# Three-layer graph attention network with linear attention and routed experts

A Trainium2 kernel in raw Bass, and a series of changes to it. Each change is traced through the code, then its result is given.

The 6250 nodes are split into 49 tiles of 128, and the edges that enter a tile are worked in slots of 512 (`SLOT = CH * P`). For each slot the tensor engine spreads destination terms into `uv_p`, the vector engine adds gathered source rows in `logits`, the scalar engine takes exponentials in `weigh`, and the vector engine builds `msg` and the selection matrix `sel`, which the tensor engine multiplies into `acc`. Each of these three engines runs `pairs` once per tile with five hooks, `after(0)` to `after(4)`, where other work is slotted in: layer 0 accumulates a linear-attention context in `bank[6]` and `bank[7]`, layer 1 applies it to the queries kept in `qT_d`, and layer 2 runs the routed experts. The engines are separate instruction streams, ordered only by semaphore counts, such as `uv_ready`, `logit_ready`, `ex_ready` and `agg_done` per slot or `mix_free` and `kq_ready` per tile, and by drains.

## The inputs

The reference program's inputs, by name, type and shape:

~~~text
x: float32 [6250, 256]
src: int32 [200000]
dst: int32 [200000]
L0_gnn_W: float32 [3, 256, 256]
L0_gnn_al: float32 [3, 8, 32]
L0_gnn_ar: float32 [3, 8, 32]
L0_gnn_b: float32 [3, 256]
L0_mix_Wq: float32 [256, 256]
L0_mix_Wkv: float32 [512, 256]
L0_mix_Wproj: float32 [256, 256]
L0_mix_bproj: float32 [256]
L0_ffn_gamma: float32 [256]
L0_ffn_beta: float32 [256]
L0_ffn_Wr: float32 [256, 8]
L0_ffn_br: float32 [8]
L0_ffn_W1: float32 [8, 256, 512]
L0_ffn_b1: float32 [8, 512]
L0_ffn_W2: float32 [8, 512, 256]
L0_ffn_b2: float32 [8, 256]
~~~

## The kernel

This version passes the check below. Parts that the changes do not touch are left out, as marked.

~~~python
import numpy as np
import concourse.bass as bass
from concourse import mybir
from contextlib import ExitStack
F32 = mybir.dt.float32
BF16 = mybir.dt.bfloat16
I32 = mybir.dt.int32
U32 = mybir.dt.uint32
U16 = mybir.dt.uint16
ALU = mybir.AluOpType
ACT = mybir.ActivationFunctionType
AX = mybir.AxisListType
P = 128
N = 6250
E = 200000
C = 256
H = 8
D = C // H
LAYERS = 3
NT = -(-N // P)
NP = NT * P
CH = 4
SLOT = CH * P
RING = 4
LISTS = 2 * RING
BATCH = 4
LEAST = 5
CTL = 11
BLK = P + P // D
THIRD = 21846
CELL = 64
SHIFT = (SLOT // CELL).bit_length() - 1
CELLS = 32
EP = CELLS * CELL * P
NO_NODE = 65535
SLOTS_MAX = EP // SLOT + LISTS
TOTAL_MAX = NT * SLOTS_MAX
ROUNDS = TOTAL_MAX // P + 9
BIG = 4096
EXT = C + 3 * H
MSG = H * (D + 1)
ROW = MSG + 2 * H
UV = 2 * H
PARTS = 3
EXPERTS = 8
HID = 512
HB = HID // P
SLOPE = 0.2
LEAK = 0.01
EPS = 1e-5
R_LOGIT, R_MAX, R_INDEX, R_D, R_T, R_W12, R_W = 0, 8, 16, 24, 28, 32, 40
SAFE = 60.0
LOW = -1e30
K_ID, K_IOTA, K_BASE, K_VALID, K_CELL, K_CINV, K_TRI, K_LAST, K_MASK, K_ONE, K_NODE = (
# ... lines 55 to 57 left out
K_PREV = K_NODE + NT + 1
K_NEXT = K_PREV + NT
K_ALL = K_NEXT + NT
# ... lines 61 to 78 left out
def build(nc, a, out):
    es = ExitStack()
    with es:
        def sb(name, shape, dt=F32):
            return es.enter_context(nc.sbuf_tensor(name, shape, dt))
        def sem(name):
            return es.enter_context(nc.semaphore(name))
        table = [nc.dram_tensor(f"table{l}", (NP, ROW), F32).ap() for l in range(LAYERS)]
        xnT_d = nc.dram_tensor("xnT_d", (NT, P, C), F32).ap()
        qT_d = nc.dram_tensor("qT_d", (NT, P, C), F32).ap()
        ctl_d = nc.dram_tensor("ctl_d", (NT, CTL), I32).ap()
        row_lists = nc.dram_tensor("row_lists", (ROUNDS * P * SLOT * 2,), I32).ap()
        dst_lists = nc.dram_tensor("dst_lists", (ROUNDS * P * SLOT,), U16).ap()
        dst16_d = nc.dram_tensor("dst16_d", (EP,), U16).ap()
# ... lines 93 to 164 left out
        def by_head(x):
            return x.rearrange("p (h d) -> p h d", h=H)
        bank = [es.enter_context(nc.psum_tensor(f"bank{i}", [P, 512], F32)) for i in range(8)]
# ... lines 168 to 214 left out
        ROWS = [[16 * (NT // 2 + 2), 16 * (NT // 2 + 1)]] + [[16 * (NT + 1), 0]] * (LAYERS - 1)
        LATE = 6
        AHEAD = LISTS
        block = es.enter_context(nc.Block())
        def tile_slots(eng, T, columns=(3, 9)):
            row = ctl[0:1, bass.ds(T, 1), columns[0]:columns[1]].rearrange("a b c -> a (b c)")
            _, values = nc.values_load_multi_w_load_instructions(row, engines=[eng.engine], min_val=0, max_val=TOTAL_MAX)
            return values
        def tile_loads(eng, T):
            row = ctl[0:1, bass.ds(T, 1), 0:5].rearrange("a b c -> a (b c)")
            _, values = nc.values_load_multi_w_load_instructions(row, engines=[eng.engine], min_val=0, max_val=EP - SLOT)
            return values
        def ring_rounds(eng):
            return eng.value_load(ctl[0:1, 0:1, 10:11].rearrange("a b c -> a (b c)"), min_val=NT // LISTS, max_val=TOTAL_MAX // LISTS)
        def exact_asked(eng, l):
            eng.wait_ge(ctl_in, 16)
            eng.wait_ge(span_ready, l + 1)
            return eng.value_load(span_flag, min_val=0, max_val=1)
        @block.sync
        def _(sp):
# ... lines 235 to 266 left out
            for l in range(LAYERS):
                def edges_of(g, start, first):
                    return nc.s_assert_within(start + (g - first) * SLOT, 0, EP - SLOT,
                                              skip_runtime_bounds_check_because="a tile's slots end inside the padding")
# ... lines 271 to 294 left out
                if l == 0:
# ... lines 296 to 298 left out
                    for dst, src in ((w1[:, :, :, :], a["W1"].rearrange("e (k p) h -> p e k h", p=P)),
                                     (w2[:, :, :, :], a["W2"].rearrange("e (k p) c -> p e k c", p=P)),
                                     (b1[:], a["b1"]), (b2[:], a["b2"]), (gb[:], a["gb"]),
                                     (wr[:], a["Wr"].rearrange("(k p) c -> p k c", p=P))):
                        sp.dma_start(dst, src).then_inc(experts_in, 16)
                with sp.Fori(2 if l == 0 else 1, LISTS // BATCH * rounds + 1) as b:
                    sp.wait_ge(slot_done[l], BATCH * b + (BATCH - 1))
# ... lines 306 to 323 left out
            def keep_destinations(i, j):
                pool.dma_start(dst_lists[bass.ds((4 * i + j) * (P * SLOT), P * SLOT)].rearrange("(p w) -> p w", p=P), dstb[:, j, :]).then_inc(rows_kept, 16)
            def keep_rows(i, j):
                pool.wait_ge(rows_whole, pool.snap(4 * i + (j + 3)))
                pool.sem_inc(turn_taken, 1)
                pool.dma_start(row_lists[bass.ds((4 * i + j) * (P * SLOT * 2), P * SLOT * 2)].rearrange("(p w) -> p w", p=P),
                               kept_rows[:, j, :].bitcast(I32)).then_inc(rows_kept, 16)
# ... lines 331 to 342 left out
                def gather_row(m, r, c, s_done):
                    pool.indirect_dma_start(gat[:, r, c, :], None, table[l],
                                            bass.IndirectOffsetOnAxis(meta[:, m, c, 0:1].bitcast(U32), 0)
                                            ).then_inc(s_done, 16)
                def announce(r, turn):
                    pool.wait_ge(slot_in[l][r], 16 * CH * turn)
                    pool.sem_inc(gathered[l], 1)
# ... lines 350 to 377 left out
        def _(act):
            def row_copy(T, b, l, turn, psum):
# ... lines 380 to 382 left out
                act.activation(hrow[:, b, MSG:ROW], psum[:, C:C + UV], ACT.Copy)
                act.activation(eler[:, bass.ds(T, 1), :].rearrange("p a c -> p (a c)"), psum[:, C:EXT], ACT.Copy).then_inc(hp_free[l], 1)
            for b in range(2):
                act.sem_inc(row_out[0][b], 16)
# ... lines 387 to 389 left out
            def deviations(T, count, turn):
                act.wait_ge(var_ready, turn)
                act.activation(rstd[:, bass.ds(T, count)], rstd[:, bass.ds(T, count)], ACT.Sqrt).then_inc(std_ready, 1)
            deviations(0, 3, 1)
            def first_copy(T, b, turn):
                act.wait_ge(xT_out[b], 16 * turn)
                act.wait_ge(xT_psum, T + 1)
                act.activation(xT[:, b, :, :].rearrange("p a b -> p (a b)"), first_tp[b][:, 0:C], ACT.Copy).then_inc(xT_ready, 1)
            first_copy(0, 0, 1)
            def first_pair(i):
                first_copy(2 * i + 1, 1, i + 1)
                row_copy(2 * i, 0, 0, i + 1, first_hp[0])
                first_copy(2 * i + 2, 0, i + 2)
                row_copy(2 * i + 1, 1, 0, i + 1, first_hp[1])
# ... lines 404 to 410 left out
            def deviation(T):
                act.wait_ge(f_var, T + 1)
                act.activation(deviate, deviate, ACT.Sqrt).then_inc(f_std, 1)
# ... lines 414 to 419 left out
            def to_features(T):
                act.wait_ge(f_tp, T + 1)
                for c in range(2):
                    act.activation(xT[:, 0, c, :], tp[:, c * P:(c + 1) * P], ACT.Identity,
                                   bias=gb[:, 2 + c:3 + c], scale=gb[:, c:c + 1]).then_inc(f_xT, 1)
            def router_tanh(T):
                act.wait_ge(f_d, T + 1)
                act.activation(rt[:, R_T:R_T + 1], rt[:, R_D:R_D + 1], ACT.Tanh, scale=0.5).then_inc(f_t, 1)
            def weights_copy(T):
                act.wait_ge(f_wT_p, T + 1)
                act.activation(wT, hp[0:EXPERTS, P:2 * P], ACT.Copy).then_inc(f_wT, 1)
            def store_tile(T):
                act.wait_ge(f_acc, T + 1)
                act.wait_ge(f_out, 16 * (T + 2))
                act.dma_start(out[bass.ds(T * P, P), :], yacc[:, bass.ds(T % 2, 1), :].rearrange("p a c -> p (a c)")
                              ).then_inc(f_out, 16)
            for l in range(LAYERS):
# ... lines 437 to 439 left out
                if l == 0:
                    act.sem_inc(q_out, 16)
                act.wait_ge(ctl_in, 16)
                def warm_exp():
                    act.drain()
                    act.activation(warm[:, 1:2], warm[:, 0:1], ACT.Exp)
                def weigh(n):
                    act.wait_ge(logit_ready[l], n)
                    act.activation(ex_p, lg[:], ACT.Exp).then_inc(ex_ready[l], 1)
                def turned(T):
                    act.wait_ge(xoT_psum[l], T + 1)
                    act.activation(xT[:, 0, :, :].rearrange("p a b -> p (a b)"), tp[:, 0:C], ACT.Copy).then_inc(xoT_ready[l], 1)
                def next_rows(T):
                    row_copy(T, 0, l + 1, T + 1, hp)
                    act.drain()
                    act.dma_start(table[l + 1][bass.ds(T * P, P), :], hrow[:, 0, :]).then_inc(row_out[l + 1][0], 16)
                def pairs(T, after):
                    shift, first, end1, end2, last, _ = tile_slots(act, T)
                    n0, n1, n2, n3 = (act.snap(v + shift) for v in (first, end1, end2, last))
                    weigh(n0)
                    after(0)
                    with act.Fori(n0 + 1, n1) as n:
                        weigh(n)
                    after(1)
                    with act.Fori(n1, n2) as n:
                        weigh(n)
                    after(2)
                    with act.Fori(n2, n3) as n:
                        weigh(n)
                    after(3)
                    weigh(n3)
                    after(4)
                def store_queries(T):
                    act.wait_ge(kq_ready, T + 1)
                    act.dma_start(qT_d[bass.ds(T, 1), :, :].rearrange("a p c -> (a p) c"), kq[:, C:2 * C]).then_inc(q_out, 16)
                def tile(T, previous):
                    def after(part):
                        if part == 1 and previous is not None:
                            turned(previous)
                            if l == 0:
                                store_queries(previous)
                        if part == 3 and l == 0:
                            act.wait_ge(mix_psum, T + 1)
                            act.wait_ge(mix_free, T + 1)
                            act.activation(vx[:, 0:C], bank[5][:, C:2 * C], ACT.Copy)
                            act.activation(neg[:, 0:C], bank[5][:, 0:C], ACT.Relu, scale=-1.0)
                            act.activation(neg[:, C:2 * C], q_psum, ACT.Relu, scale=-1.0)
                            load_input((T + 1) % NT)
                            act.drain()
                            act.activation(epos, neg, ACT.Exp, scale=-1.0).then_inc(exp_ready, 1)
                        if part == 2:
                            if previous is not None:
                                next_rows(previous)
                            if l == 1:
                                act.wait_ge(at_psum, T + 1)
                                load_queries((T + 1) % NT)
                        if part == 3 and l == 1:
                            act.wait_ge(atT_psum, T + 1)
                            act.activation(ats, bank[7][:, 0:C], ACT.Copy).then_inc(ats_ready, 1)
                    pairs(T, after)
                def experts(part, T, following, done, paired):
                    if part == 0 and T is not None:
                        gelu(T, 0)
                        gelu(T, 1)
                    if part == 1:
                        if done is not None:
                            store_tile(done)
                        if T is not None:
                            router_tanh(T)
                        if T is not None:
                            gelu(T, 2)
                            gelu(T, 3)
                        if following is not None:
                            deviation(following)
                    if part == 2 and T is not None:
                        gelu(T, 4)
                        gelu(T, 5)
                    if part == 3 and T is not None:
                        weights_copy(T)
                        gelu(T, 6)
                        gelu(T, 7)
                    if part == 4 and following is not None:
                        to_features(following)
                    if paired:
                        warm_exp()
                def last_tile(T, expert, following, done):
                    pairs(T, lambda part: experts(part, expert, following, done, True))
                def load_input(T):
                    act.dma_start(xnTs.rearrange("p b n -> p (b n)"),
                                  xnT_d[bass.ds(T, 1), :, :].rearrange("a p c -> (a p) c")).then_inc(xnT_in, 16)
                def load_queries(T):
                    act.dma_start(qTs.rearrange("p b n -> p (b n)"),
                                  qT_d[bass.ds(T, 1), :, :].rearrange("a p c -> (a p) c")).then_inc(qT_in, 16)
                if l == 0:
                    act.activation(warm[:, 0:1], zb[:, 0:1], ACT.Copy)
                    act.drain()
                    act.activation(warm[:, 1:2], warm[:, 0:1], ACT.Exp)
                    load_input(0)
                if l == 1:
                    load_queries(0)
                if l + 1 < LAYERS:
                    tile(0, None)
                    with act.Fori(1, NT) as T:
                        tile(T, T - 1)
                    turned(NT - 1)
                    if l == 0:
                        store_queries(NT - 1)
                    next_rows(NT - 1)
                    act.wait_ge(xnT_in if l == 0 else qT_in, 16 * (NT + 1))
                else:
                    act.wait_ge(experts_in, 16 * LATE)
                    act.sem_inc(f_out, 16)
                    act.sem_inc(f_out, 16)
                    warm_exp()
                    last_tile(0, None, None, None)
                    last_tile(1, None, 0, None)
# ... lines 556 to 558 left out
                    for part in range(5):
                        experts(part, NT - 2, NT - 1, NT - 3, False)
                    for part in range(5):
                        experts(part, NT - 1, None, NT - 2, False)
                    store_tile(NT - 1)
                if l == 0:
                    act.wait_ge(q_out, 16 * (NT + 1))
        @block.vector
        def _(dve):
            dve_v = nc.vector
            def res_tile(T):
                return res[:, bass.ds(T, 1), :].rearrange("p a c -> p (a c)")
            dve.wait_ge(k_in, 16)
            dve.wait_ge(d_in, 16)
            lo, hi = small[:, 0:CELLS], small[:, 32:32 + CELLS]
            dve_v.tensor_reduce(lo, dcell, AX.X, ALU.min)
            dve_v.tensor_reduce(hi, dcell, AX.X, ALU.max)
            top = small[:, 64:64 + NT]
            dve_v.tensor_scalar(top, base[:, 0:NT], float(P - 1), None, ALU.add)
            dve.drain()
            NC = NT * CELLS
# ... lines 580 to 675 left out
            for src, at in ((albc, C), (arbc, C + UV)):
# ... lines 677 to 680 left out
                dve.drain()
            dve_v.tensor_scalar(wflat[:, :, C + H:C + UV], wflat[:, :, C:C + H], SLOPE, None, ALU.mult).then_inc(ext_ready, 1)
            dve.sem_inc(rows_whole, 2)
            dve.wait_ge(ctl_in, 16)
# ... lines 685 to 697 left out
            def find_lists(b, j):
                dve_v.tensor_scalar(below, iota[0:NT, :], begins, None, ALU.is_ge)
                dve.drain()
                dve_v.scalar_tensor_tensor(covers, iota[0:NT, :], ends, below, ALU.is_le, ALU.mult).then_inc(mask_ready, 1)
                dve.drain()
                dve_v.tensor_scalar(small[0:NT, 2:4], small[0:NT, 2:4], -float(P), None, ALU.add)
# ... lines 704 to 712 left out
            def real_rows(j):
                dve_v.tensor_copy(kept_rows[:, j, :], kept_rows[:, j, :].bitcast(I32)).then_inc(rows_real, 1)
# ... lines 715 to 740 left out
            def inverse(T, count, turn):
                dve.wait_ge(std_ready, turn)
                dve.sem_inc(turn_taken, 1)
                dve_v.reciprocal(rstd[:, bass.ds(T, count)], rstd[:, bass.ds(T, count)])
                dve.drain()
            def first(T, b):
                dve.wait_ge(xn_free, T + 1)
                dve_v.tensor_scalar(xn[:, b, :], res_tile(T), mv[:, bass.ds(T, 1), 0:1].rearrange("p a b -> p (a b)"),
                                    rstd[:, bass.ds(T, 1)], ALU.subtract, ALU.mult).then_inc(xn_ready, 1)
# ... lines 750 to 760 left out
            def normalise(T):
                dve.wait_ge(f_std, T + 1)
                dve_v.reciprocal(deviate, deviate)
                dve.drain()
                dve_v.tensor_scalar(xn[:, 1, :], res_tile(T), bag[:, 0, 0:1], deviate, ALU.subtract, ALU.mult).then_inc(f_xn, 1)
# ... lines 766 to 788 left out
            def out_tile(T):
                return yacc[:, bass.ds(T % 2, 1), :].rearrange("p a c -> p (a c)")
            def gather_expert(T, e):
# ... lines 792 to 794 left out
                dve_v.scalar_tensor_tensor(out_tile(T), y_psum[e % 2][:, 0:C], rt[:, R_W + e:R_W + e + 1],
                                           res_tile(T) if e == 0 else out_tile(T), ALU.mult, ALU.add).then_inc(f_yd, 1)
                dve.drain()
            def finish_tile(T):
# ... lines 799 to 803 left out
            def experts(part, T, following):
                if part == 0 and T is not None:
                    largest_two(T)
                if part == 1 and T is not None:
                    weights(T)
                    gather_expert(T, 0)
                    gather_expert(T, 1)
                if part == 2:
                    if following is not None:
                        normalise(following)
                    if T is not None:
                        gather_expert(T, 2)
                        gather_expert(T, 3)
                if part == 3 and T is not None:
                    gather_expert(T, 4)
                    gather_expert(T, 5)
                if part == 4 and T is not None:
                    gather_expert(T, 6)
# ... lines 822 to 848 left out
            def reference_logits(l):
# ... lines 850 to 898 left out
                dve_v.tensor_copy(part[2], rest).then_inc(uvb_ready, 1)
            dve_v.memset(uvb[:, NT, :, :], 0.0)
            for l in range(LAYERS):
                dve.wait_ge(hp_free[l], NT + (2 if l == 0 else 1))
                if l == 0:
                    dve.wait_ge(lists_kept, 1)
# ... lines 905 to 913 left out
                if l == 0:
                    dve.wait_ge(late_in, 16 * LATE)
                    dve_v.tensor_tensor(b_bc[:, 2, :], b_bc[:, 2, :], bproj[:], ALU.add)
                def selectT(g, T, done):
                    dve.wait_ge(list_ready[l], g)
                    dve_v.tensor_scalar(selT[:], dstb[:, bass.ds(g % LISTS, 1), :].rearrange("p a e -> p (a e)"),
                                        node[:, bass.ds(T, 1)], None, ALU.is_equal).then_inc(done, 1)
                selectT(1, 0, selT_first)
                def rows_of(g):
                    return gat[:, bass.ds(g % RING, 1), :, :].rearrange("p a c w -> p (a c) w")
                def logits(T, g, n, g_next, T_next, opening=False):
                    dve.wait_ge(uv_ready[l], n)
                    dve_v.tensor_reduce(lg2[:], uv_p[:, 0:CH * PARTS * UV].rearrange("p (c k w) -> p c w k", k=PARTS, w=UV), AX.X, ALU.add)
                    dve.drain()
                    if opening:
                        dve_v.tensor_scalar(iota_t[:], iota, base[:, bass.ds(T, 1)], None, ALU.add)
                    dve.wait_ge(gathered[l], g)
                    dve_v.tensor_tensor(lg2[:], rows_of(g)[:, :, MSG:ROW], lg2[:], ALU.add)
                    dve.drain()
                    dve_v.tensor_tensor(lg[:], lg2[:, :, 0:H], lg2[:, :, H:UV], ALU.max).then_inc(logit_ready[l], 1)
                    selectT(g_next, T_next, selT_ready[l])
                def messages(g, n):
                    dve.wait_ge(ex_ready[l], n)
                    dve_v.scalar_tensor_tensor(
                        msg[:, bass.ds(n % 2, 1), :, :].rearrange("p a c (h d) -> p (a c) h d", h=H),
                        ex_p.unsqueeze(3).to_broadcast([P, CH, H, D + 1]), 1.0,
                        rows_of(g)[:, :, 0:MSG].rearrange("p c (h d) -> p c h d", h=H), ALU.min, ALU.mult)
                def select(g, n, done):
                    dve.wait_ge(agg_done[l], n)
                    dve_v.tensor_tensor(sel[:], iota_t[:].unsqueeze(1).to_broadcast([P, CH, P]),
                                        meta[:, bass.ds(g % LISTS, 1), :, 1:2].rearrange("p a c w -> p (a c) w").to_broadcast([P, CH, P]),
                                        ALU.is_equal).then_inc(done, 1)
                xo = xn[:, 0, :]
                def divide(T, n_next):
                    dve.wait_ge(agg_done[l], n_next)
                    dve_v.tensor_scalar(rec[:], by_head(acc[:, 0:MSG])[:, :, D], 1e-37, None, ALU.max)
                    dve.drain()
                    dve_v.reciprocal(rec[:], rec[:])
                    dve.drain()
                    dve_v.tensor_tensor(by_head(xo), by_head(acc[:, 0:MSG])[:, :, 0:D],
                                        rec[:].unsqueeze(2).to_broadcast([P, H, D]), ALU.mult).then_inc(acc_free[l], 1)
                def activate(T):
# ... lines 956 to 958 left out
                    if l + 1 < LAYERS:
                        dve_v.scalar_tensor_tensor(xo, xo, LEAK, xo, ALU.mult, ALU.max).then_inc(xo_ready[l], 1)
                    else:
                        dve_v.tensor_tensor(res_tile(T), res_tile(T), xo, ALU.add)
                        dve.drain()
# ... lines 964 to 967 left out
                        dve_v.tensor_scalar(deviate, bag[:, 0, 1:2], 1.0 + EPS, EPS * EPS, ALU.mult, ALU.add).then_inc(f_var, 1)
                def pairs(T, previous, after):
                    shift, first = tile_slots(dve, T, (3, 5))
                    n_first = dve.snap(first + shift)
                    logits(T, first, n_first, first + 1, T, True)
                    messages(first, n_first)
                    if l + 1 < LAYERS:
                        end1, end2, last, g_next, unshared = tile_slots(dve, T, (5, 10))
                    if previous is not None:
                        divide(previous, n_first)
                    select(first, n_first, tile_first[l])
                    if l + 1 == LAYERS:
                        end1, end2, last, g_next, unshared = tile_slots(dve, T, (5, 10))
                    if previous is not None:
                        if l + 1 < LAYERS:
                            activate(previous)
                        else:
                            dve.drain()
                        dve.sem_inc(turn_taken, 1)
                        with dve.Fori(unshared, first + 2):
                            dve.sem_inc(slot_done[l], 1)
                    else:
                        dve.drain()
                        dve.sem_inc(slot_done[l], 1)
                    after(0)
                    for part, (begin, end) in enumerate(((first + 1, end1), (end1, end2), (end2, last))):
                        with dve.Fori(begin, end) as g:
                            n = dve.snap(g + shift)
                            logits(T, g, n, g + 1, T)
                            messages(g, n)
                            select(g, n, slot_done[l])
                        after(1 + part)
                    n_last = dve.snap(last + shift)
                    logits(T, last, n_last, g_next, T + 1)
                    messages(last, n_last)
                    select(last, n_last, tile_last[l])
                    after(4)
                def attend(T):
                    at_p = bank[5][:, 0:2 * BLK].rearrange("p (b n) -> p b n", b=2)
                    dve.wait_ge(at_psum, T + 1)
                    dve_v.tensor_scalar(den, at_p[:, :, P:BLK], 1e-6, None, ALU.max)
                    dve.drain()
                    dve_v.reciprocal(den, den)
                    dve.drain()
                    dve_v.tensor_tensor(att.rearrange("p (b h d) -> p b h d", b=2, d=D), at_p[:, :, 0:P].rearrange("p b (h d) -> p b h d", d=D),
                                        den.unsqueeze(3).to_broadcast([P, 2, P // D, D]), ALU.mult).then_inc(at_ready, 1)
                def attended(T):
                    dve.wait_ge(o_psum, T + 1)
                    dve_v.tensor_tensor(res_tile(T), res_tile(T), bank[6][:, 0:C], ALU.add).then_inc(o_free, 1)
                def tile(T, previous):
                    def after(part):
                        if l == 0 and part == 4:
                            dve.wait_ge(mix_free, T + 1)
                            dve.wait_ge(q_out, 16 * (T + 1))
                            dve.wait_ge(exp_ready, T + 1)
                            dve_v.tensor_copy(vx[:, C:C + 1], valid[:, bass.ds(T, 1)])
                            dve_v.scalar_tensor_tensor(kq[:, 0:C], bank[5][:, 0:C], 0.0, epos[:, 0:C], ALU.max, ALU.add)
                            dve_v.scalar_tensor_tensor(kq[:, C:2 * C], q_psum, 0.0, epos[:, C:2 * C], ALU.max, ALU.add).then_inc(kq_ready, 1)
                        if l == 1 and part == 1 and previous is not None:
                            attended(previous)
                        if l == 1 and part == 2:
                            attend(T)
                    pairs(T, previous, after)
                if l + 1 < LAYERS:
                    tile(0, None)
                    with dve.Fori(1, NT) as T:
                        tile(T, T - 1)
                    shift, _, _, _, last, _ = tile_slots(dve, NT - 1)
                    divide(NT - 1, dve.snap(last + shift + 1))
                    activate(NT - 1)
                    if l == 1:
                        attended(NT - 1)
                else:
                    dve.wait_ge(experts_in, 16 * LATE)
                    dve.sem_inc(f_yd, 2)
                    def last_tile(T, expert, following, done):
                        def after(part):
                            if part == 0 and done is not None:
                                finish_tile(done)
                            experts(part, expert, following)
                            if part == 1 and following is not None:
                                activate(following)
                        pairs(T, following, after)
# ... lines 1051 to 1065 left out
                if l == 0:
                    dve.wait_ge(ctx_done, 1)
                    mask = kc[:, K_MASK:K_MASK + P]
                    for b in range(2):
                        dve_v.tensor_tensor(ctxk[:, b, 0:P], bank[6 + b][:, b * P:(b + 1) * P], mask, ALU.mult)
                        dve_v.tensor_scalar(ctxk[:, b, P:BLK], mask.rearrange("p (h d) -> p h d", d=D)[:, :, 0], bank[6 + b][:, C:C + 1], None, ALU.mult)
                    dve.drain()
                    dve.sem_inc(ctx_ready, 1)
        @block.tensor
        def _(pe):
# ... lines 1076 to 1078 left out
            pe.matmul(tp[0:NT, 0:P], fl[:, 0, :], ident, start=True, stop=True)
            pe.matmul(tp[0:NT, P:2 * P], fl[:, 1, :], ident, start=True, stop=True).then_inc(flagsT_ready, 1)
            pe.wait_ge(ranges_ready, 1)
            pe.matmul(tp[0:NT, 258:259], kc[0:NT, K_PREV:K_PREV + NT], small[0:NT, 238:239], start=True, stop=True).then_inc(prev_ready, 1)
            pe.wait_ge(slots_ready, 1)
            held = small[0:NT, 239:242]
            pe.matmul(tp[0:NT, 260:263], kc[0:NT, K_TRI:K_TRI + NT], held, start=True, stop=True)
            pe.matmul(tp[0:NT, 263:266], ones[0:NT, 0:NT], held, start=True, stop=True)
            pe.matmul(tp[0:NT, 266:269], kc[0:NT, K_NEXT:K_NEXT + NT], held, start=True, stop=True).then_inc(sums_ready, 1)
            pe.wait_ge(ctl_ready, 1)
            pe.wait_ge(ext_ready, 1)
# ... lines 1090 to 1092 left out
            with pe.Fori(0, (ring_rounds(pe) + 65) // 64) as i:
                for j in range(4):
                    pe.wait_ge(mask_ready, pe.snap(4 * i + (j + 1)))
                    pe.matmul(tp[:, 272:274], sel[0:NT, 0, :], small[0:NT, 0:2], start=True, stop=True).then_inc(offset_ready, 1)
                for j in range(4):
                    pe.wait_ge(rows_real, pe.snap(4 * i + (j + 1)))
# ... lines 1099 to 1103 left out
            def project(T, l, b, hp, s_before=None):
                pe.wait_ge(hp_free[l], T + 1)
                for k in range(2):
                    last = pe.matmul(hp[:, 0:EXT], xT[:, b, k, :], wext[:, l, k, :], start=(k == 0), stop=(k == 1))
                    if k == 0 and s_before is not None:
                        last.then_inc(s_before, 1)
                last.then_inc(h_done[l], 1)
            def turn_tile(src, s_done, tp=tp):
                pe.transpose(tp[:, 0:P], src[:, 0:P], ident)
                pe.transpose(tp[:, P:2 * P], src[:, P:C], ident).then_inc(s_done, 1)
            def first(T, b):
                pe.wait_ge(xn_ready, T + 2)
                turn_tile(xn[:, 1 - b, :], xT_psum, first_tp[1 - b])
                pe.wait_ge(xT_ready, T + 1)
                project(T, 0, b, first_hp[b], xn_free)
# ... lines 1119 to 1125 left out
            def zeros(dst, start, stop):
                return pe.matmul(dst, zb[:, 0:P], zb[:, 0:dst.shape[1]], start=start, stop=stop)
            def turn_next(T):
                pe.wait_ge(f_xn, T + 1)
                turn_tile(xn[:, 1, :], f_tp)
# ... lines 1131 to 1135 left out
            def turn_weights(T):
                pe.wait_ge(f_w, T + 1)
                pe.matmul(hp[0:EXPERTS, P:2 * P], rt[:, R_W:R_W + EXPERTS], ident, start=True, stop=True).then_inc(f_wT_p, 1)
            def up(e):
                for k in range(HB):
# ... lines 1141 to 1159 left out
            def experts(part, T, following):
                if part == 0 and T is not None:
                    up(2)
                    down(T, 1)
                    up(3)
                if part in (1, 2) and T is not None:
                    down(T, 2 * part)
                    up(2 * part + 2)
                    if part == 2:
                        turn_weights(T)
                    down(T, 2 * part + 1)
                    up(2 * part + 3)
                if part == 3 and T is not None:
                    down(T, 6)
                    down(T, 7)
                if part == 3 and following is not None:
                    if T is not None:
                        pe.wait_ge(f_wT, T + 1)
                    turn_next(following)
            for l in range(LAYERS):
                pe.wait_ge(extremes, l + 1)
                pe.matmul(tp[0:2 * H, 0:P], small[:, 0:2 * H], ident, start=True, stop=True).then_inc(extremesT, 1)
                pe.wait_ge(spread, l + 1)
                pe.matmul(tp[:, 0:2 * H], ones[0:2 * H, :], small[0:2 * H, 32:48], start=True, stop=True).then_inc(spread_done, 1)
                def prepare(T):
                    for c in range(CH):
                        last = pe.matmul(uv_p[:, c * PARTS * UV:(c + 1) * PARTS * UV], selT[:, c * P:(c + 1) * P],
                                         uvb[:, bass.ds(T, 1), :, :].rearrange("p a k w -> p (a k w)"), start=True, stop=True)
                    last.then_inc(uv_ready[l], 1)
                def prepare_next(m, T):
                    pe.wait_ge(selT_ready[l], m)
                    prepare(T)
                with pe.If(exact_asked(pe, l) > 0), pe.Fori(0, NT) as T:
                    pe.wait_ge(seg_max[l], T + 1)
                    for h in range(H):
                        last = pe.transpose(bank[6 + h // 4][:, (h % 4) * P:(h % 4 + 1) * P], seg[:, h, :], ident)
                    last.then_inc(seg_turned[l], 1)
                pe.wait_ge(uvb_ready, l + 1)
                if l == 0:
                    pe.wait_ge(late_in, 16 * LATE)
                    pe.sem_inc(mix_free, 1)
                    for b in range(2):
                        zeros(bank[6 + b][:, 0:C + 1], True, False)
                pe.wait_ge(selT_first, l + 1)
                prepare(0)
                def aggregate(m, opens=False, closes=False):
                    for c in range(CH):
                        last = pe.matmul(acc[:, 0:MSG], sel[:, c, :], msg[:, bass.ds(m % 2, 1), c, :].rearrange("p a m -> p (a m)"),
                                         start=opens and c == 0, stop=closes and c + 1 == CH)
                    last.then_inc(agg_done[l], 1)
                def pairs(T, after, opening=None):
                    shift, first = tile_slots(pe, T, (3, 5))
                    m0 = pe.snap(first + AHEAD)
                    n0 = pe.snap(m0 + shift)
                    if opening is not None:
                        begin_experts(opening)
                    prepare_next(n0, T)
                    m1, m2, m3 = (pe.snap(v + AHEAD) for v in tile_slots(pe, T, (5, 8)))
                    pe.wait_ge(acc_free[l], T + 1)
                    pe.wait_ge(tile_first[l], T + 1)
                    aggregate(n0, opens=True)
                    after(0)
                    for part, (begin, end) in enumerate(((m0 + 1, m1), (m1, m2), (m2, m3))):
                        with pe.Fori(begin, end) as m:
                            n = pe.snap(m + shift)
                            prepare_next(n, T)
                            pe.wait_ge(slot_done[l], m)
                            aggregate(n)
                        after(1 + part)
                    n3 = pe.snap(m3 + shift)
                    prepare_next(n3, T + 1)
                    pe.wait_ge(tile_last[l], T + 1)
                    aggregate(n3, closes=True)
                    after(4)
                def turn_last(T):
                    pe.wait_ge(xo_ready[l], T + 1)
                    pe.wait_ge(hp_free[l + 1], T + 1)
                    turn_tile(xn[:, 0, :], xoT_psum[l])
                def add_context(T):
                    pe.wait_ge(kq_ready, T + 1)
                    for b in range(2):
                        last = pe.matmul(bank[6 + b][:, 0:C + 1], kq[:, b * P:(b + 1) * P], vx, start=False, stop=False)
                    last.then_inc(mix_free, 1)
                def project_last(T):
                    pe.wait_ge(xoT_ready[l], T + 1)
                    project(T, l + 1, 0, hp)
                def tile(T, previous):
                    def after(part):
                        if part == 0 and previous is not None:
                            turn_last(previous)
                            if l == 0:
                                add_context(previous)
                        if part == 2 and l == 0:
                            for c in range(2):
                                last = pe.matmul(bank[5][:, :], xnTs[:, c, :], wkvT[:, c, :], start=(c == 0), stop=(c == 1))
                            last.then_inc(mix_psum, 1)
                        if part == 1:
                            if previous is not None:
                                project_last(previous)
                            if l == 0:
                                pe.wait_ge(xnT_in, 16 * (T + 1))
                                for o in range(2):
                                    for c in range(2):
                                        pe.matmul(q_psum[:, o * P:(o + 1) * P], wqT[:, c, o * P:(o + 1) * P],
                                                  xnTs[:, c, :], start=(c == 0), stop=(c == 1))
                            else:
                                pe.wait_ge(ctx_ready, 1)
                                pe.wait_ge(qT_in, 16 * (T + 1))
                                for b in range(2):
                                    last = pe.matmul(bank[5][:, b * BLK:(b + 1) * BLK], qTs[:, b, :], ctxk[:, b, :], start=True, stop=True)
                                last.then_inc(at_psum, 1)
                        if part == 3 and l == 1:
                            pe.wait_ge(at_ready, T + 1)
                            turn_tile(att, atT_psum, bank[7])
                        if part == 4 and l == 1:
                            pe.wait_ge(ats_ready, T + 1)
                            pe.wait_ge(o_free, T + 1)
                            for b in range(2):
                                last = pe.matmul(bank[6][:, 0:C], ats[:, b * P:(b + 1) * P], wpT[:, b, :], start=(b == 0), stop=(b == 1))
                            last.then_inc(o_psum, 1)
                    pairs(T, after)
                if l + 1 < LAYERS:
                    tile(0, None)
                    with pe.Fori(1, NT) as T:
                        tile(T, T - 1)
                    turn_last(NT - 1)
                    if l == 0:
                        add_context(NT - 1)
                    project_last(NT - 1)
                else:
                    pe.wait_ge(experts_in, 16 * LATE)
                    def last_tile(T, expert, following):
                        pairs(T, lambda part: experts(part, expert, following), expert)
                    last_tile(0, None, None)
                    last_tile(1, None, 0)
                    last_tile(2, 0, 1)
                    with pe.Fori(3, NT) as T:
# ... lines 1297 to 1303 left out
                if l == 0:
                    zeros(bank[6][:, 0:C + 1], False, True)
                    zeros(bank[7][:, 0:C + 1], False, True).then_inc(ctx_done, 1)
def kernel(**inputs):
    import concourse.bacc as bacc
# ... lines 1309 to 1316 left out
    named = {
        "x": x, "edges": edges.reshape(-1), "dst": np.ascontiguousarray(edges[:, 1]), "consts": constants(),
        "W": v["L0_gnn_W"], "al": v["L0_gnn_al"].reshape(LAYERS, C), "ar": v["L0_gnn_ar"].reshape(LAYERS, C),
        "b": v["L0_gnn_b"], "wqT": v["L0_mix_Wq"].T, "wkvT": v["L0_mix_Wkv"].T, "wpT": v["L0_mix_Wproj"].T,
        "bproj": v["L0_mix_bproj"], "br": v["L0_ffn_br"], "Wr": v["L0_ffn_Wr"], "W1": v["L0_ffn_W1"],
        "b1": v["L0_ffn_b1"].reshape(EXPERTS * HB, P).T, "W2": v["L0_ffn_W2"], "b2": v["L0_ffn_b2"],
# ... lines 1323 to 1326 left out
    for name, array in named.items():
        arrays[f"in_{name}"] = np.ascontiguousarray(array)
        aps[name] = nc.dram_tensor(f"in_{name}", array.shape, mybir.dt.from_np(array.dtype), kind="ExternalInput").ap()
    out = nc.dram_tensor("out_x", (NP, C), F32, kind="ExternalOutput").ap()
# ... lines 1331 to 1335 left out
~~~

## The check

Each version is built for the chip and then run in the instruction-level simulator with its race detector on. The run must end, and the outputs must be finite and agree with the reference within bounds. A version can fail by a data race (a PSUM bank conflict among them), a semaphore race, a deadlock, NaN or inf, wrong values, a read of memory that it has not written, or a refusal by the build. The simulator fills memory that was never written with NaN and refuses most reads of bytes that still belong to an earlier tile.

## Change 1, to the kernel above

~~~diff
--- before.py
+++ after.py
@@ -922,13 +922,17 @@
                 def rows_of(g):
                     return gat[:, bass.ds(g % RING, 1), :, :].rearrange("p a c w -> p (a c) w")
                 def logits(T, g, n, g_next, T_next, opening=False):
-                    dve.wait_ge(uv_ready[l], n)
-                    dve_v.tensor_reduce(lg2[:], uv_p[:, 0:CH * PARTS * UV].rearrange("p (c k w) -> p c w k", k=PARTS, w=UV), AX.X, ALU.add)
-                    dve.drain()
                     if opening:
                         dve_v.tensor_scalar(iota_t[:], iota, base[:, bass.ds(T, 1)], None, ALU.add)
+                    dve.wait_ge(uv_ready[l], n)
+                    if l + 1 < LAYERS:
+                        uv_e = uv_p[:, 0:CH * UV].rearrange("p (c w) -> p c w", w=UV)
+                    else:
+                        uv_e = lg2[:]
+                        dve_v.tensor_reduce(uv_e, uv_p[:, 0:CH * PARTS * UV].rearrange("p (c k w) -> p c w k", k=PARTS, w=UV), AX.X, ALU.add)
+                        dve.drain()
                     dve.wait_ge(gathered[l], g)
-                    dve_v.tensor_tensor(lg2[:], rows_of(g)[:, :, MSG:ROW], lg2[:], ALU.add)
+                    dve_v.tensor_tensor(lg2[:], rows_of(g)[:, :, MSG:ROW], uv_e, ALU.add)
                     dve.drain()
                     dve_v.tensor_tensor(lg[:], lg2[:, :, 0:H], lg2[:, :, H:UV], ALU.max).then_inc(logit_ready[l], 1)
                     selectT(g_next, T_next, selT_ready[l])
@@ -1183,8 +1187,13 @@
                 pe.matmul(tp[:, 0:2 * H], ones[0:2 * H, :], small[0:2 * H, 32:48], start=True, stop=True).then_inc(spread_done, 1)
                 def prepare(T):
                     for c in range(CH):
-                        last = pe.matmul(uv_p[:, c * PARTS * UV:(c + 1) * PARTS * UV], selT[:, c * P:(c + 1) * P],
-                                         uvb[:, bass.ds(T, 1), :, :].rearrange("p a k w -> p (a k w)"), start=True, stop=True)
+                        if l + 1 < LAYERS:
+                            for k in range(PARTS):
+                                last = pe.matmul(uv_p[:, c * UV:(c + 1) * UV], selT[:, c * P:(c + 1) * P],
+                                                 uvb[:, bass.ds(T, 1), k, :].rearrange("p a w -> p (a w)"), start=(k == 0), stop=(k + 1 == PARTS))
+                        else:
+                            last = pe.matmul(uv_p[:, c * PARTS * UV:(c + 1) * PARTS * UV], selT[:, c * P:(c + 1) * P],
+                                             uvb[:, bass.ds(T, 1), :, :].rearrange("p a k w -> p (a k w)"), start=True, stop=True)
                     last.then_inc(uv_ready[l], 1)
                 def prepare_next(m, T):
                     pe.wait_ge(selT_ready[l], m)
~~~

For layers before the last, `prepare` sums the `PARTS` pieces in `uv_p` by accumulating matmuls and `logits` reads that sum directly, while the opening write of `iota_t` moves ahead of the `uv_ready` wait. Two things are to be checked: whether each accumulation group in `uv_p` yields its full sum beside its neighbours in the bank, and whether `iota_t` is rewritten only after the previous tile's `select` has read it.

Chunk `c` owns columns `c * UV` to `(c + 1) * UV`, 16 of 64, and its three matmuls run from `start=(k == 0)` to `stop=(k + 1 == PARTS)` before chunk `c + 1` begins. By the Trainium skill (PSUM — Partial Sum Buffer), a starting matmul clears the written bits of its whole bank and leaves the data. Chunk `c` is finished when that happens, so all four sums stand when `uv_ready[l]` rises.

`iota_t` is read by `select`. A tile ends with `select(last, n_last, tile_last[l])`. In layer 0, part 4 follows with waits on `mix_free`, `q_out` and `exp_ready` and three operations on `vx` and `kq`. The next `pairs` then writes `iota_t` as the first operation of `logits`.

The newest proof is `dve.wait_ge(ex_ready[l], n)` in `messages`, which covers the `lg` maximum. `selectT`, the message product and `select` come after it. `exp_ready` is posted in part 3, before the last slot; `mix_free` and `q_out` at these counts answer the tile before; and in the printed lines only the tensor engine waits on `tile_last`. With no drain between, the write of `iota_t` races with that read.

Verdict: it fails with a data race.

Result: the version failed with a data race.

~~~text
RaceCondition: Single-core race (core 0)
WRITE(iota_t) without proper synchronization with prior op READ(iota_t) which is DVE instruction #638, but this WRITE is only synchronized with DVE instructions through #635.
Prior Instruction I-3959 : DVE TensorTensor out=[dt.float32@sel_set:[[512, 128], [1, 512]]] in=[dt.float32@iota_t_set:[[128, 128], [0, 4], [1, 128]], dt.int32@meta_set:R[DVE_tmp_3968][[64, 128], [2, 4], [0, 128]]] op=AluOpType.is_equal  update:S[tile_last0]++1
[cut]
~~~

## Change 2, to the kernel above

~~~diff
--- before.py
+++ after.py
@@ -1268,6 +1268,11 @@
                                 for b in range(2):
                                     last = pe.matmul(bank[5][:, b * BLK:(b + 1) * BLK], qTs[:, b, :], ctxk[:, b, :], start=True, stop=True)
                                 last.then_inc(at_psum, 1)
+                        if part == 4 and l == 0:
+                            pe.wait_ge(kq_ready, T + 1)
+                            for b in range(2):
+                                last = pe.matmul(bank[6 + b][:, 0:C + 1], kq[:, b * P:(b + 1) * P], vx, start=False, stop=False)
+                            last.then_inc(mix_free, 1)
                         if part == 3 and l == 1:
                             pe.wait_ge(at_ready, T + 1)
                             turn_tile(att, atT_psum, bank[7])
@@ -1283,8 +1288,6 @@
                     with pe.Fori(1, NT) as T:
                         tile(T, T - 1)
                     turn_last(NT - 1)
-                    if l == 0:
-                        add_context(NT - 1)
                     project_last(NT - 1)
                 else:
                     pe.wait_ge(experts_in, 16 * LATE)
~~~

The change adds the layer-0 context matmuls to part 4 of each tile on the tensor engine and removes the closing `add_context(NT - 1)`, leaving the part 0 call in place. Two things are to be checked: whether each tile's `kq` and `vx` product enters `bank[6 + b]` exactly once, and whether the count of `mix_free` lets `vx` and `kq` be rewritten only after their last read.

`add_context(previous)` still runs in part 0 of tiles 1 to 48, and the new matmuls run in part 4 of tiles 0 to 48. Between part 4 of tile `T` and part 0 of tile `T + 1` nothing rewrites `kq` or `vx`, so the same product enters `bank[6 + b]` again. Tiles 0 to 47 are added twice and tile 48 once.

`mix_free` now rises twice per tile, while its waits still ask for `T + 1`, so it no longer proves the part 0 read. Another count does: `vx` is rewritten after `mix_psum` at `T + 1`, posted in the tensor engine's part 2, behind part 0. `kq` is rewritten after `exp_ready`, which follows that. There is no race.

The sums decide. `attend` divides columns `0:P` by the column `P:BLK` terms, both linear in these banks, so a common factor of two would cancel. Tile 48 has 6250 - 6144 = 106 real rows, and they carry half weight in every mean. The shifted result is added into `res_tile` and goes through the expert choice in `largest_two`, so the output departs from the reference.

Verdict: it gives wrong values.

Result: the version gave wrong values.

~~~text
output 0 (6250, 256): relative error 2.220e-02 (under 2e-2 is asked for); farthest at (773, 59): 0.5860587358474731 for -0.8779737949371338
~~~

## Change 3, to the kernel above

~~~diff
--- before.py
+++ after.py
@@ -476,26 +476,28 @@
                     def after(part):
                         if part == 1 and previous is not None:
                             turned(previous)
+                        if part == 2:
                             if l == 0:
-                                store_queries(previous)
-                        if part == 3 and l == 0:
-                            act.wait_ge(mix_psum, T + 1)
-                            act.wait_ge(mix_free, T + 1)
-                            act.activation(vx[:, 0:C], bank[5][:, C:2 * C], ACT.Copy)
-                            act.activation(neg[:, 0:C], bank[5][:, 0:C], ACT.Relu, scale=-1.0)
-                            act.activation(neg[:, C:2 * C], q_psum, ACT.Relu, scale=-1.0)
-                            load_input((T + 1) % NT)
-                            act.drain()
-                            act.activation(epos, neg, ACT.Exp, scale=-1.0).then_inc(exp_ready, 1)
-                        if part == 2:
+                                act.wait_ge(mix_psum, T + 1)
+                                act.wait_ge(mix_free, T + 1)
+                                act.activation(vx[:, 0:C], bank[5][:, C:2 * C], ACT.Copy)
+                                act.activation(neg[:, 0:C], bank[5][:, 0:C], ACT.Relu, scale=-1.0)
+                                act.activation(neg[:, C:2 * C], q_psum, ACT.Relu, scale=-1.0)
                             if previous is not None:
                                 next_rows(previous)
+                            if l == 0:
+                                load_input((T + 1) % NT)
+                                act.drain()
+                                act.activation(epos, neg, ACT.Exp, scale=-1.0).then_inc(exp_ready, 1)
                             if l == 1:
                                 act.wait_ge(at_psum, T + 1)
                                 load_queries((T + 1) % NT)
                         if part == 3 and l == 1:
                             act.wait_ge(atT_psum, T + 1)
                             act.activation(ats, bank[7][:, 0:C], ACT.Copy).then_inc(ats_ready, 1)
+                        if part == 4 and l == 0:
+                            act.wait_ge(kq_ready, T + 1)
+                            act.dma_start(qT_d[bass.ds(T, 1), :, :].rearrange("a p c -> (a p) c"), kq[:, C:2 * C]).then_inc(q_out, 16)
                     pairs(T, after)
                 def experts(part, T, following, done, paired):
                     if part == 0 and T is not None:
@@ -542,8 +544,6 @@
                     with act.Fori(1, NT) as T:
                         tile(T, T - 1)
                     turned(NT - 1)
-                    if l == 0:
-                        store_queries(NT - 1)
                     next_rows(NT - 1)
                     act.wait_ge(xnT_in if l == 0 else qT_in, 16 * (NT + 1))
                 else:
@@ -1016,7 +1016,7 @@
                     dve_v.tensor_tensor(res_tile(T), res_tile(T), bank[6][:, 0:C], ALU.add).then_inc(o_free, 1)
                 def tile(T, previous):
                     def after(part):
-                        if l == 0 and part == 4:
+                        if l == 0 and part == 3:
                             dve.wait_ge(mix_free, T + 1)
                             dve.wait_ge(q_out, 16 * (T + 1))
                             dve.wait_ge(exp_ready, T + 1)
@@ -1235,11 +1235,6 @@
                     pe.wait_ge(xo_ready[l], T + 1)
                     pe.wait_ge(hp_free[l + 1], T + 1)
                     turn_tile(xn[:, 0, :], xoT_psum[l])
-                def add_context(T):
-                    pe.wait_ge(kq_ready, T + 1)
-                    for b in range(2):
-                        last = pe.matmul(bank[6 + b][:, 0:C + 1], kq[:, b * P:(b + 1) * P], vx, start=False, stop=False)
-                    last.then_inc(mix_free, 1)
                 def project_last(T):
                     pe.wait_ge(xoT_ready[l], T + 1)
                     project(T, l + 1, 0, hp)
@@ -1247,27 +1242,29 @@
                     def after(part):
                         if part == 0 and previous is not None:
                             turn_last(previous)
-                            if l == 0:
-                                add_context(previous)
-                        if part == 2 and l == 0:
-                            for c in range(2):
-                                last = pe.matmul(bank[5][:, :], xnTs[:, c, :], wkvT[:, c, :], start=(c == 0), stop=(c == 1))
-                            last.then_inc(mix_psum, 1)
                         if part == 1:
                             if previous is not None:
                                 project_last(previous)
                             if l == 0:
                                 pe.wait_ge(xnT_in, 16 * (T + 1))
+                                for c in range(2):
+                                    pe.matmul(bank[5][:, :], xnTs[:, c, :], wkvT[:, c, :], start=(c == 0), stop=(c == 1))
                                 for o in range(2):
                                     for c in range(2):
-                                        pe.matmul(q_psum[:, o * P:(o + 1) * P], wqT[:, c, o * P:(o + 1) * P],
-                                                  xnTs[:, c, :], start=(c == 0), stop=(c == 1))
+                                        last = pe.matmul(q_psum[:, o * P:(o + 1) * P], wqT[:, c, o * P:(o + 1) * P],
+                                                         xnTs[:, c, :], start=(c == 0), stop=(c == 1))
+                                last.then_inc(mix_psum, 1)
                             else:
                                 pe.wait_ge(ctx_ready, 1)
                                 pe.wait_ge(qT_in, 16 * (T + 1))
                                 for b in range(2):
                                     last = pe.matmul(bank[5][:, b * BLK:(b + 1) * BLK], qTs[:, b, :], ctxk[:, b, :], start=True, stop=True)
                                 last.then_inc(at_psum, 1)
+                        if part == 4 and l == 0:
+                            pe.wait_ge(kq_ready, T + 1)
+                            for b in range(2):
+                                last = pe.matmul(bank[6 + b][:, 0:C + 1], kq[:, b * P:(b + 1) * P], vx, start=False, stop=False)
+                            last.then_inc(mix_free, 1)
                         if part == 3 and l == 1:
                             pe.wait_ge(at_ready, T + 1)
                             turn_tile(att, atT_psum, bank[7])
@@ -1283,8 +1280,6 @@
                     with pe.Fori(1, NT) as T:
                         tile(T, T - 1)
                     turn_last(NT - 1)
-                    if l == 0:
-                        add_context(NT - 1)
                     project_last(NT - 1)
                 else:
                     pe.wait_ge(experts_in, 16 * LATE)
~~~

The change moves layer 0's mixing work earlier, so that each tile's projections, exponentials, `kq`, query store and context matmuls all fall within its own `pairs` call. Two things are to be checked: whether the waits on `mix_psum`, `exp_ready`, `kq_ready`, `mix_free` and `q_out` can all be met without a cycle, and whether `bank[5]`, `q_psum`, `xnTs` and `vx` are rewritten only after their last readers finish.

Follow tile `T`. Part 1 on the tensor engine needs `xnT_in` at `16 * (T + 1)`, from `load_input` in the scalar engine's part 2 one tile earlier, or `load_input(0)`. Its six mixing matmuls post `mix_psum`. The scalar engine's part 2 needs that and `mix_free` at `T + 1`: one initial increment and `T` from earlier part 4s. It posts `exp_ready`. The vector engine's part 3 takes it, finds `q_out` at 16 + 16`T` from earlier stores, and posts `kq_ready` for part 4 on the other two. Each of these waits points to an earlier part or tile, so no circle closes.

`bank[5]` and `q_psum` are next written in part 1 of `T + 1`, behind part 4's wait on `kq_ready`, which follows the vector reads and, through `exp_ready`, the scalar reads. `load_input` refills `xnTs` after `mix_psum`, which sits on the last of the six; the Trainium skill (TensorE: Matmul & The Clock Gate) has matmuls complete in program order. `vx` waits for `mix_free`, posted by the context matmuls; `kq` waits for that and `q_out`. The closing wait on `q_out` finds 16 × 50.

Verdict: it passes the check.

Result: the version passed the check.

## Change 4, to the kernel above

~~~diff
--- before.py
+++ after.py
@@ -923,13 +923,17 @@
                     return gat[:, bass.ds(g % RING, 1), :, :].rearrange("p a c w -> p (a c) w")
                 def logits(T, g, n, g_next, T_next, opening=False):
                     dve.wait_ge(uv_ready[l], n)
-                    dve_v.tensor_reduce(lg2[:], uv_p[:, 0:CH * PARTS * UV].rearrange("p (c k w) -> p c w k", k=PARTS, w=UV), AX.X, ALU.add)
+                    if l + 1 < LAYERS:
+                        uv_e = uv_p[:, 0:CH * UV].rearrange("p (c w) -> p c w", w=UV)
+                    else:
+                        uv_e = lg2[:]
+                        dve_v.tensor_reduce(uv_e, uv_p[:, 0:CH * PARTS * UV].rearrange("p (c k w) -> p c w k", k=PARTS, w=UV), AX.X, ALU.add)
+                        dve.drain()
+                    dve.wait_ge(gathered[l], g)
+                    dve_v.tensor_tensor(lg2[:], rows_of(g)[:, :, MSG:ROW], uv_e, ALU.add)
                     dve.drain()
                     if opening:
                         dve_v.tensor_scalar(iota_t[:], iota, base[:, bass.ds(T, 1)], None, ALU.add)
-                    dve.wait_ge(gathered[l], g)
-                    dve_v.tensor_tensor(lg2[:], rows_of(g)[:, :, MSG:ROW], lg2[:], ALU.add)
-                    dve.drain()
                     dve_v.tensor_tensor(lg[:], lg2[:, :, 0:H], lg2[:, :, H:UV], ALU.max).then_inc(logit_ready[l], 1)
                     selectT(g_next, T_next, selT_ready[l])
                 def messages(g, n):
~~~

For layers before the last, `logits` takes `uv_e` directly from the first `CH * UV` columns of `uv_p` instead of reducing, and the opening write of `iota_t` moves below the `lg2` addition. Two things are to be checked: whether those columns hold the complete sums in the layout that `prepare` writes, and whether the write of `iota_t` is complete before `select` reads it.

`prepare` is untouched by the diff. Its matmul for chunk `c` fills columns `c * PARTS * UV` to `(c + 1) * PARTS * UV`, 48 at a time, with piece `k` at 48`c` + 16`k`; the four chunks span 192 columns. In layers 0 and 1, `uv_e` reads columns 0 to 63 as four rows of 16. Row 0 is piece 0 of chunk 0, row 1 its piece 1, row 2 its piece 2, and row 3 is piece 0 of chunk 1. No row is a sum, and rows 1 to 3 belong to other chunks' edges.

The `iota_t` write now follows the drain behind the `lg2` addition, which closes the previous tile's `select`. The `lg` maximum is issued after it and posts `logit_ready`; `messages` waits on the resulting `ex_ready` before `select` reads, so this place holds.

All 64 columns are written, so nothing is refused. The destination's share of each logit is cut to one piece in chunk 0 and taken from the wrong place in the other three. Edges of one destination get unrelated offsets, which `divide` cannot cancel, and the weighted sums are wrong.

Verdict: it gives wrong values.

Result: the version gave wrong values.

~~~text
output 0 (6250, 256): relative error 3.591e-02 (under 2e-2 is asked for); farthest at (6186, 221): 1.0506634712219238 for 2.8770604133605957
~~~

## Change 5, to the kernel above

~~~diff
--- before.py
+++ after.py
@@ -922,14 +922,20 @@
                 def rows_of(g):
                     return gat[:, bass.ds(g % RING, 1), :, :].rearrange("p a c w -> p (a c) w")
                 def logits(T, g, n, g_next, T_next, opening=False):
+                    if opening:
+                        dve_v.tensor_scalar(iota_t[:], iota, base[:, bass.ds(T, 1)], None, ALU.add)
                     dve.wait_ge(uv_ready[l], n)
-                    dve_v.tensor_reduce(lg2[:], uv_p[:, 0:CH * PARTS * UV].rearrange("p (c k w) -> p c w k", k=PARTS, w=UV), AX.X, ALU.add)
+                    if l + 1 < LAYERS:
+                        uv_e = uv_p[:, 0:CH * UV].rearrange("p (c w) -> p c w", w=UV)
+                    else:
+                        uv_e = lg2[:]
+                        dve_v.tensor_reduce(uv_e, uv_p[:, 0:CH * PARTS * UV].rearrange("p (c k w) -> p c w k", k=PARTS, w=UV), AX.X, ALU.add)
+                        dve.drain()
+                    dve.wait_ge(gathered[l], g)
+                    dve_v.tensor_tensor(lg2[:], rows_of(g)[:, :, MSG:ROW], uv_e, ALU.add)
                     dve.drain()
                     if opening:
                         dve_v.tensor_scalar(iota_t[:], iota, base[:, bass.ds(T, 1)], None, ALU.add)
-                    dve.wait_ge(gathered[l], g)
-                    dve_v.tensor_tensor(lg2[:], rows_of(g)[:, :, MSG:ROW], lg2[:], ALU.add)
-                    dve.drain()
                     dve_v.tensor_tensor(lg[:], lg2[:, :, 0:H], lg2[:, :, H:UV], ALU.max).then_inc(logit_ready[l], 1)
                     selectT(g_next, T_next, selT_ready[l])
                 def messages(g, n):
@@ -1183,8 +1189,13 @@
                 pe.matmul(tp[:, 0:2 * H], ones[0:2 * H, :], small[0:2 * H, 32:48], start=True, stop=True).then_inc(spread_done, 1)
                 def prepare(T):
                     for c in range(CH):
-                        last = pe.matmul(uv_p[:, c * PARTS * UV:(c + 1) * PARTS * UV], selT[:, c * P:(c + 1) * P],
-                                         uvb[:, bass.ds(T, 1), :, :].rearrange("p a k w -> p (a k w)"), start=True, stop=True)
+                        if l + 1 < LAYERS:
+                            for k in range(PARTS):
+                                last = pe.matmul(uv_p[:, c * UV:(c + 1) * UV], selT[:, c * P:(c + 1) * P],
+                                                 uvb[:, bass.ds(T, 1), k, :].rearrange("p a w -> p (a w)"), start=(k == 0), stop=(k + 1 == PARTS))
+                        else:
+                            last = pe.matmul(uv_p[:, c * PARTS * UV:(c + 1) * PARTS * UV], selT[:, c * P:(c + 1) * P],
+                                             uvb[:, bass.ds(T, 1), :, :].rearrange("p a k w -> p (a k w)"), start=True, stop=True)
                     last.then_inc(uv_ready[l], 1)
                 def prepare_next(m, T):
                     pe.wait_ge(selT_ready[l], m)
~~~

For layers before the last, `prepare` accumulates the `PARTS` pieces in `uv_p` and `logits` reads the sum directly; the opening call writes `iota_t` both at its start and after the `lg2` addition. Two things are to be checked: whether both writes of `iota_t` are ordered against the `select` reads before and after them, and whether each `uv_p` group holds its full sum when `logits` reads it.

Take the second `iota_t` write first. It stands behind the `dve.drain()` that follows the `lg2` addition, so everything issued earlier on the vector engine is done. The `lg` maximum after it posts `logit_ready[l]`, and `messages` waits on the answering `ex_ready[l]` before the tile's first `select` reads.

The first write opens `logits`, ahead of `dve.wait_ge(uv_ready[l], n)`. In front of it is the previous tile's `select(last, n_last, tile_last[l])`, which reads `iota_t`, and in layer 0 part 4's three operations. The wait that proves the most vector work is the one on `ex_ready[l]` in `messages`; it covers everything through `lg`, leaving `selectT`, the message product and `select` unproved. `mix_free`, `q_out` and `exp_ready` in part 4 come from events that do not follow that `select`. The next drain is below the write. The read and the first write are unordered.

In `uv_p` each chunk closes its three-piece group before the next `start` clears written bits, which leaves data in place, so `logits` would read full sums. The race on `iota_t` alone stops this version.

Verdict: it fails with a data race.

Result: the version failed with a data race.

~~~text
RaceCondition: Single-core race (core 0)
WRITE(iota_t) without proper synchronization with prior op READ(iota_t) which is DVE instruction #639, but this WRITE is only synchronized with DVE instructions through #636.
Prior Instruction I-3960 : DVE TensorTensor out=[dt.float32@sel_set:[[512, 128], [1, 512]]] in=[dt.float32@iota_t_set:[[128, 128], [0, 4], [1, 128]], dt.int32@meta_set:R[DVE_tmp_3969][[64, 128], [2, 4], [0, 128]]] op=AluOpType.is_equal  update:S[tile_last0]++1
[cut]
~~~

## Change 6, on top of change 3

~~~diff
--- before.py
+++ after.py
@@ -469,9 +469,6 @@
                     after(3)
                     weigh(n3)
                     after(4)
-                def store_queries(T):
-                    act.wait_ge(kq_ready, T + 1)
-                    act.dma_start(qT_d[bass.ds(T, 1), :, :].rearrange("a p c -> (a p) c"), kq[:, C:2 * C]).then_inc(q_out, 16)
                 def tile(T, previous):
                     def after(part):
                         if part == 1 and previous is not None:
@@ -1038,7 +1035,6 @@
                     if l == 1:
                         attended(NT - 1)
                 else:
-                    dve.wait_ge(experts_in, 16 * LATE)
                     dve.sem_inc(f_yd, 2)
                     def last_tile(T, expert, following, done):
                         def after(part):
~~~

The change deletes the definition of `store_queries` on the scalar engine and the vector engine's wait on `experts_in` at the start of the last layer. Two things are to be checked: whether no call of `store_queries` remains, and whether every vector-engine access to buffers loaded under `experts_in` is still ordered after those loads by some other wait.

In the version it starts from, the query store is written out in the scalar engine's part 4, and neither `tile` nor the code after its loop calls `store_queries`. Removing the definition takes away a name with no caller; `q_out` still receives one store per tile.

`experts_in` is raised by six loads, `w1`, `w2`, `b1`, `b2`, `gb` and `wr`, 16 each, which is `16 * LATE` = 96. In the last layer the vector engine begins with `selectT` and `logits`, which touch `dstb`, `node`, `selT`, `uv_p`, `lg2`, `iota`, `base`, `iota_t`, `gat` and `lg`, none of the six. Then `messages` waits on `ex_ready[l]`. That increment comes from `weigh`, and the scalar engine passes `act.wait_ge(experts_in, 16 * LATE)` before its first `last_tile`.

So everything from the first `messages` on, `activate`, `normalise` and the expert calls included, follows all six loads. `normalise` also waits on `f_std`, posted behind the same scalar wait. `dve.sem_inc(f_yd, 2)` now fires sooner, but the tensor engine keeps its own `pe.wait_ge(experts_in, 16 * LATE)` ahead of its first `last_tile`.

Verdict: it passes the check.

Result: the version passed the check.
